# A change to a kernel

A Trainium2 kernel in Tile for eight cores. Each change is traced through the code before it is run; then its result is given, and at the end why.

## The reference

~~~python
import numpy as np
import jax
import jax.numpy as jnp
def _softmax(x, axis=-1):
    return jax.nn.softmax(x, axis=axis)
def _gelu(x):
    return jax.nn.gelu(x, approximate=True)
def _silu(x):
    return jax.nn.silu(x)
def _sigmoid(x):
    return jax.nn.sigmoid(x)
def _layernorm(x, axis=-1, eps=1e-05):
    m = jnp.mean(x, axis=axis, keepdims=True)
    v = jnp.var(x, axis=axis, keepdims=True)
    return (x - m) / jnp.sqrt(v + eps)
def _scatter_add(tgt, idx, src, axis=0):
    return tgt.at[idx].add(src)
def _segment_sum(src, seg, n):
    return jax.ops.segment_sum(src, seg, n)
kernel_name = 'mk_flamingo_gated_d1_seqx_r8_ebb956'
def setup_float32(seed: int=0):
    np.random.seed(seed)
    _w = jnp.asarray
    def _rec_inputs():
        import jax
        import jax.numpy as jnp
        _rk = jax.random.key(0)
        x = -0.0002928 + 1 * jax.random.normal(jax.random.fold_in(_rk, 1), (32, 100, 128), jnp.float32)
        _lenS = 100 - jax.random.randint(jax.random.fold_in(_rk, 7), (32,), 0, max(1, 100 // 4) + 1, jnp.int32)
        _lenS2 = 1444 - jax.random.randint(jax.random.fold_in(_rk, 8), (32,), 0, max(1, 1444 // 4) + 1, jnp.int32)
        _ctx_1024P = jax.random.normal(jax.random.fold_in(_rk, 11), (32, 16, 128), jnp.float32)
        _ctx_1024c = jax.random.dirichlet(jax.random.fold_in(_rk, 511), 0.3 * jnp.ones((16,), jnp.float32), (32, 1444))
        _ctx_1024t = jnp.einsum('bsk,bkd->bsd', _ctx_1024c, _ctx_1024P)
        _ctx_1024t = _ctx_1024t * jax.lax.rsqrt(jnp.mean(jnp.square(_ctx_1024t)) + 1e-12) * 0.953939
        ctx_1024 = -0.000292821 + 1.00034 * (_ctx_1024t + 0.3 * jax.random.normal(jax.random.fold_in(_rk, 611), (32, 1444, 128), jnp.float32))
        _g = jax.random.normal(jax.random.fold_in(_rk, 9001), (2, 1), jnp.float32)
        _g = jnp.sign(_g) * jnp.maximum(jnp.abs(_g), 1.0) + (_g == 0) * 1.0
        g_xattn = _g[0]
        g_ffn = _g[1]
        return (x, ctx_1024, g_xattn, g_ffn)
    x, ctx_1024, g_xattn, g_ffn = _rec_inputs()
    def _L0_xattn_setup():
        import jax, jax.numpy as jnp
        import numpy as np
        HIDDEN = 128
        HEADS = 16
        HEAD_DIM = HIDDEN // HEADS
        SCALE = 1.0 / np.sqrt(HEAD_DIM).astype(np.float32)
        key = jax.random.key(0)
        ks = jax.random.split(key, 8)
        b, t = (2, 256)
        x = jax.random.normal(ks[0], (b, t, HIDDEN), dtype=jnp.float32)
        context = x
        s = 0.02
        Wq = jax.random.normal(ks[1], (HIDDEN, HIDDEN), dtype=jnp.float32) * s
        Wk = jax.random.normal(ks[2], (HIDDEN, HIDDEN), dtype=jnp.float32) * s
        Wv = jax.random.normal(ks[3], (HIDDEN, HIDDEN), dtype=jnp.float32) * s
        Wo = jax.random.normal(ks[4], (HIDDEN, HIDDEN), dtype=jnp.float32) * s
        bo = jnp.zeros((HIDDEN,), dtype=jnp.float32)
        return {'x': x, 'context': context, 'Wq': Wq, 'Wk': Wk, 'Wv': Wv, 'Wo': Wo, 'bo': bo}
    _L0_xattn_all = _L0_xattn_setup()
    _L0_xattn_in = {k: v for k, v in _L0_xattn_all.items() if k in ('Wq', 'Wk', 'Wv', 'Wo', 'bo')}
    del _L0_xattn_all
    def _L0_ffn_setup():
        import jax, jax.numpy as jnp
        import numpy as np
        HIDDEN = 128
        NUM_EXPERTS = 8
        TOP_K = 2
        key = jax.random.key(0)
        k_x, k_r, k_w1, k_w2 = jax.random.split(key, 4)
        x = jax.random.normal(k_x, (4, 256, HIDDEN), dtype=jnp.float32)
        router_w = jax.random.normal(k_r, (NUM_EXPERTS, HIDDEN), dtype=jnp.float32) * HIDDEN ** (-0.5)
        w1 = jax.random.normal(k_w1, (NUM_EXPERTS, HIDDEN, 2 * HIDDEN), dtype=jnp.float32) * HIDDEN ** (-0.5)
        w2 = jax.random.normal(k_w2, (NUM_EXPERTS, 2 * HIDDEN, HIDDEN), dtype=jnp.float32) * (2 * HIDDEN) ** (-0.5)
        return {'x': x, 'router_w': router_w, 'w1': w1, 'w2': w2}
    _L0_ffn_all = _L0_ffn_setup()
    _L0_ffn_in = {k: v for k, v in _L0_ffn_all.items() if k in ('router_w', 'w1', 'w2')}
    del _L0_ffn_all
    return {'x': x, 'ctx_1024': ctx_1024, 'g_xattn': g_xattn, 'g_ffn': g_ffn, 'L0_xattn_Wq': _L0_xattn_in['Wq'], 'L0_xattn_Wk': _L0_xattn_in['Wk'], 'L0_xattn_Wv': _L0_xattn_in['Wv'], 'L0_xattn_Wo': _L0_xattn_in['Wo'], 'L0_xattn_bo': _L0_xattn_in['bo'], 'L0_ffn_router_w': _L0_ffn_in['router_w'], 'L0_ffn_w1': _L0_ffn_in['w1'], 'L0_ffn_w2': _L0_ffn_in['w2']}
def reference_float32(x, ctx_1024, g_xattn, g_ffn, L0_xattn_Wq, L0_xattn_Wk, L0_xattn_Wv, L0_xattn_Wo, L0_xattn_bo, L0_ffn_router_w, L0_ffn_w1, L0_ffn_w2):
    import jax
    import jax.numpy as jnp
    def _L0_xattn_ref(x, context, Wq, Wk, Wv, Wo, bo):
        import jax, jax.numpy as jnp
        import numpy as np
        HIDDEN = 128
        HEADS = 16
        HEAD_DIM = HIDDEN // HEADS
        SCALE = 1.0 / np.sqrt(HEAD_DIM).astype(np.float32)
        b, t, c = x.shape
        kv_t = context.shape[1]
        q = x @ Wq.T
        k = context @ Wk.T
        v = context @ Wv.T
        q = q.reshape(b, t, HEADS, HEAD_DIM).transpose(0, 2, 1, 3)
        k = k.reshape(b, kv_t, HEADS, HEAD_DIM).transpose(0, 2, 1, 3)
        v = v.reshape(b, kv_t, HEADS, HEAD_DIM).transpose(0, 2, 1, 3)
        scores = jnp.einsum('bhqd,bhkd->bhqk', q, k) * SCALE
        causal = jnp.tril(jnp.ones((t, kv_t), dtype=bool))
        scores = jnp.where(causal[None, None, :, :], scores, -jnp.inf)
        probs = jax.nn.softmax(scores, axis=-1)
        y = jnp.einsum('bhqk,bhkd->bhqd', probs, v)
        y = y.transpose(0, 2, 1, 3).reshape(b, t, c)
        return y @ Wo.T + bo
    def _L0_ffn_ref(x, router_w, w1, w2):
        import jax, jax.numpy as jnp
        import numpy as np
        HIDDEN = 128
        NUM_EXPERTS = 8
        TOP_K = 2
        bsz, seq, hidden = x.shape
        tokens = x.reshape(-1, hidden)
        logits = tokens @ router_w.T
        topk_vals, topk_idx = jax.lax.top_k(logits, TOP_K)
        weights = jax.nn.softmax(topk_vals, axis=-1)
        h = jnp.einsum('td,edf->etf', tokens, w1)
        h = jax.nn.gelu(h, approximate=False)
        out_all = jnp.einsum('etf,efd->etd', h, w2)
        out_ted = jnp.transpose(out_all, (1, 0, 2))
        gathered = jnp.take_along_axis(out_ted, topk_idx[:, :, None], axis=1)
        output = jnp.sum(weights[:, :, None] * gathered, axis=1)
        return output.reshape(bsz, seq, hidden)
    x = x + jnp.tanh(g_xattn[0]) * _L0_xattn_ref(_layernorm(x, axis=-1), ctx_1024, L0_xattn_Wq, L0_xattn_Wk, L0_xattn_Wv, L0_xattn_Wo, L0_xattn_bo)
    x = x + jnp.tanh(g_ffn[0]) * _L0_ffn_ref(_layernorm(x, axis=-1), L0_ffn_router_w, L0_ffn_w1, L0_ffn_w2)
    return x
_drawn_inputs = setup_float32
def setup_float32(seed=0):
    import zlib
    import numpy as np
    out = dict(_drawn_inputs(seed))
    spreads = {'L0_xattn_bo': (0.0, 0.1)}
    factors = {'L0_xattn_Wq': 8.0, 'L0_xattn_Wk': 8.0}
    for name, (base, spread) in spreads.items():
        noise = np.random.default_rng([zlib.crc32(name.encode()), seed]).standard_normal(out[name].shape)
        drawn = base * np.exp(spread * noise) if base else spread * noise
        out[name] = jnp.asarray(drawn.astype(out[name].dtype))
    for name, factor in factors.items():
        out[name] = (out[name] * factor).astype(out[name].dtype)
    return out
def setup_inputs():
    return {k: jnp.asarray(v).astype(jnp.bfloat16) for k, v in setup_float32(0).items()}
def reference(**inputs):
    out = reference_float32(**{k: v.astype(jnp.float32) for k, v in inputs.items()})
    return jax.tree.map(lambda v: v.astype(jnp.bfloat16), out)
~~~

## The kernel

This version passes the check below.

~~~python
import numpy as np
from concourse import bass, mybir
from concourse.libnrt import ArmIdentity
from concourse.replica_groups import get_dma_mask_from_physical
F32 = mybir.dt.float32
BF = mybir.dt.bfloat16
ALU = mybir.AluOpType
ACT = mybir.ActivationFunctionType
ENG = mybir.EngineType
CORES = ("core_a", "core_b", "hbm")
NB, T, D, E = 4, 100, 128, 8
NK = 448
def input_shard_spec():
    return {"x": (CORES, None, None), "ctx_1024": (CORES, None, None)}
def kernel(tc, ins, outs):
    nc = tc.nc
    x, ctx, out = ins["x"], ins["ctx_1024"], outs[0]
    SCALE = float(1.0 / np.sqrt(np.float32(8)))
    SHIFT = -30.0
    uid = [0]
    with (
        tc.sbuf_pool(name="sb", bufs=1) as sb,
        tc.psum_pool(name="ps", bufs=1) as ps,
        tc.manual_schedule(engines={ENG.PE, ENG.Activation, ENG.DVE, ENG.Pool, ENG.SP}),
    ):
        def bank(k, shape, dt=F32, nb=1):
            uid[0] += 1
            n = int(np.prod(shape[1:]))
            t = ps.tile(
                [128, nb * (512 if dt == F32 else 1024)], dt, offset=2048 * k, name=f"b{k}_{uid[0]}"
            )
            v = t[0 : shape[0], 0:n]
            if len(shape) == 3:
                v = v.rearrange("p (a b) -> p a b", a=shape[1])
            elif len(shape) == 4:
                v = v.rearrange("p (a b c) -> p a b c", a=shape[1], b=shape[2])
            return v
        def S(shape, dt, nm):
            return sb.tile(shape, dt, name=nm)
        xt = S([T, 2, 2, D], BF, "xt")
        nc.sync.dma_start(
            out=xt[:].rearrange("p h j d -> p h (j d)"),
            in_=x.rearrange("b t d -> (b t d)").rearrange("(h p f) -> p h f", h=2, p=T),
        )
        ct = S([T, 4, D], BF, "ct")
        nc.scalar.dma_start(
            out=ct[:].rearrange("q r d -> q (r d)"),
            in_=ctx[:, 0:T, :].rearrange("b (p r) d -> b p (r d)", r=4),
        )
        wa = {n: S([D, D], BF, "wa" + n) for n in ["Wk", "Wq", "Wv", "Wo"]}
        nc.sync.dma_start(out=wa["Wk"][:], in_=ins["L0_xattn_Wk"][:, :])
        nc.sync.dma_start(out=wa["Wq"][:], in_=ins["L0_xattn_Wq"][:, :])
        nc.scalar.dma_start(out=wa["Wv"][:], in_=ins["L0_xattn_Wv"][:, :])
        gs = S([T, 2], BF, "gs")
        nc.sync.dma_start(out=gs[:, 0:1], in_=ins["g_xattn"][:].partition_broadcast(T))
        nc.sync.dma_start(out=gs[:, 1:2], in_=ins["g_ffn"][:].partition_broadcast(T))
        bo = S([T, D], BF, "bo")
        nc.sync.dma_start(out=bo[:], in_=ins["L0_xattn_bo"][:].partition_broadcast(T))
        rw = S([E, D], BF, "rw")
        nc.sync.dma_start(out=rw[:], in_=ins["L0_ffn_router_w"][:, :])
        nc.sync.dma_start(out=wa["Wo"][:], in_=ins["L0_xattn_Wo"][:, :])
        w1s = S([D, E, 256], BF, "w1s")
        nc.sync.dma_start(out=w1s[:], in_=ins["L0_ffn_w1"].rearrange("e d f -> d e f"))
        w2s = S([128, E, 2, D], BF, "w2s")
        nc.sync.dma_start(
            out=w2s[:].rearrange("p e c d -> p e (c d)"),
            in_=ins["L0_ffn_w2"].rearrange("e (p c) d -> p e (c d)", c=2),
        )
        warm_in = S([128, 512], BF, "warm_in")
        nc.vector.memset(warm_in[:], 0.0)
        def warm(n, k, cols=512):
            w = bank(k, [128, cols])
            for _ in range(n):
                nc.tensor.matmul(w, warm_in[:, 0:128], warm_in[:, 0:cols], start=True, stop=True)
        scr = S([1, 2], F32, "scr")
        nc.vector.memset(scr[:], 0.0)
        nc.scalar.activation(scr[:, 1:2], scr[:, 0:1], ACT.Exp)
        identb = S([128, 128], BF, "identb")
        nc.gpsimd.memset(identb[:], 1.0)
        nc.gpsimd.affine_select(
            identb[:], identb[:], pattern=[[-1, 128]], compare_op=ALU.is_equal, fill=0.0, base=0, channel_multiplier=1
        )
        tri = S([128, 64], BF, "tri")
        nc.vector.memset(tri[:], 1.0)
        for hh in range(2):
            tv = tri[64 * hh : 64 * hh + 64, :]
            nc.gpsimd.affine_select(
                tv, tv, pattern=[[1, 64]], compare_op=ALU.is_ge, fill=0.0, base=0, channel_multiplier=-1
            )
        ntri = S([128, 36], BF, "ntri")
        nc.vector.memset(ntri[:], 0.0)
        for hh in range(2):
            tv = ntri[64 * hh : 64 * hh + 64, :]
            nc.gpsimd.affine_select(
                tv, tv, pattern=[[1, 36]], compare_op=ALU.is_ge, fill=-1e30, base=0, channel_multiplier=-1
            )
        hm3 = S([128, 4, 4], F32, "hm3")
        nc.vector.memset(hm3[:], 1.0)
        nc.gpsimd.affine_select(
            hm3[:], hm3[:], pattern=[[-32, 4], [-8, 4]], compare_op=ALU.is_ge, fill=0.0, base=0, channel_multiplier=1
        )
        nc.gpsimd.affine_select(
            hm3[:], hm3[:], pattern=[[32, 4], [8, 4]], compare_op=ALU.is_ge, fill=0.0, base=7, channel_multiplier=-1
        )
        sts = S([T, 4, 2, 9], F32, "sts")
        nc.vector.memset(sts[:], 0.0)
        nc.vector.memset(sts[:, :, :, 8:9], 128.0 * 1e-5)
        ones = S([T, 2], BF, "ones")
        nc.vector.memset(ones[:], 1.0)
        mhalf = S([T, 1], F32, "mhalf")
        nc.vector.memset(mhalf[:], -0.5)
        identf = S([128, 128], F32, "identf")
        nc.vector.tensor_copy(identf[:], identb[:])
        hm = S([128, 4], F32, "hm")
        nc.vector.tensor_reduce(
            hm[:], hm3[:].rearrange("p g j -> p j g"), axis=mybir.AxisListType.X, op=ALU.max
        )
        ctT = S([D, NK], BF, "ctT")
        nc.vector.memset(ctT[:, 400:NK], 0.0)
        vx = S([128, 4, 16, 9], BF, "vx")
        nc.vector.memset(vx[:, :, :, 8:9], 1.0)
        pA = [[S([128, 828], BF, f"pA{h}{g}") for g in range(2)] for h in range(2)]
        pB = [[S([128, 288], BF, f"pB{h}{g}") for g in range(2)] for h in range(2)]
        for h in range(2):
            for g in range(2):
                nc.vector.memset(pA[h][g][:, 800:828], 0.0)
        hTs = [S([128, 2, 428], BF, f"hT{i}") for i in range(5)]
        for i in range(5):
            nc.vector.memset(hTs[i][:, :, 400:428], 0.0)
        def ln_apply(dst, src, mv, rs):
            for j in range(2):
                nc.vector.tensor_scalar(
                    dst[:, j, :], src[:, j, :], mv[:, j, 0:1], rs[:, j : j + 1], ALU.subtract, ALU.mult
                )
        def ln_bn(src, i):
            for j in range(2):
                nc.vector.bn_stats(sts[:, i, j, 0:6], src[:, j, :])
        def ln_agg(i, nm=""):
            mv = S([T, 2, 2], F32, f"mv{i}{nm}")
            for j in range(2):
                nc.vector.bn_aggr(mv[:, j, :], sts[:, i, j, :])
            return mv
        def ln_pow(mv, i, nm=""):
            rs = S([T, 2], F32, f"rs{i}{nm}")
            nc.gpsimd.tensor_tensor(rs[:], mv[:, :, 1], mhalf[:].to_broadcast([T, 2]), ALU.pow)
            return mv, rs
        xc = [S([T, 2, D], BF, f"xc{h}") for h in range(2)]
        def ln_center(h, src, mv):
            for j in range(2):
                nc.vector.tensor_scalar(xc[h][:, j, :], src[:, j, :], mv[:, j, 0:1], None, ALU.subtract)
        def ln_scale(h, dst, rs):
            for j in range(2):
                nc.vector.tensor_scalar(dst[:, j, :], xc[h][:, j, :], rs[:, j : j + 1], None, ALU.mult)
        def wtrans(n, k, eng):
            p = bank(k, [128, D], BF)
            nc.tensor.transpose(p, wa[n][:], identb[:])
            w = S([128, D], BF, n + "T")
            eng(w[:], p)
            return w[:]
        qx = [S([128, 2, 4, T], BF, f"qx{h}") for h in range(2)]
        xn = [S([T, 2, D], BF, f"xn{h}") for h in range(2)]
        def query_T(h, copy):
            px = bank(6, [128, 2, T], BF)
            for j in range(2):
                nc.tensor.transpose(px[:, j, :], xn[h][:, j, :], identb[0:T, 0:T])
            xnT = S([128, 2 * T], BF, f"xnT{h}")
            copy(xnT[:].rearrange("p (t j) -> p j t", j=2), px)
            return xnT
        def q_mm(xnT, k):
            psq = bank(k, [128, 2, T])
            nc.tensor.matmul(psq.rearrange("p b t -> p (b t)"), WqT, xnT[:], start=True, stop=True)
            return psq
        warm(6, 7)
        pst = bank(0, [128, 4, T], BF)
        for r in range(4):
            nc.tensor.transpose(pst[:, r, :], ct[:, r, :], identb[0:T, 0:T])
        nc.scalar.copy(
            ctT[:, 0:400].rearrange("p (b q r) -> p r b q", b=4, r=4), pst.rearrange("p r (b q) -> p r b q", b=4)
        )
        ln_bn(xt[:, 0, :, :], 0)
        ln10 = ln_pow(ln_agg(0), 0)
        ln_bn(xt[:, 1, :, :], 1)
        mv1 = ln_agg(1)
        WkT = wtrans("Wk", 1, nc.vector.tensor_copy)
        ln11 = ln_pow(mv1, 1)
        selg = S([128, 4, 128], BF, "selg")
        nc.gpsimd.memset(selg[:], 1.0)
        nc.gpsimd.affine_select(
            selg[:], selg[:], pattern=[[-1, 4], [0, 128]], compare_op=ALU.is_equal, fill=0.0, base=-4,
            channel_multiplier=1,
        )
        WqT = wtrans("Wq", 2, nc.scalar.copy)
        psk = bank(4, [128, NK])
        nc.tensor.matmul(psk, WkT, ctT[:], start=True, stop=True)
        kT = S([128, NK], BF, "kT")
        nc.scalar.copy(kT[:], psk)
        ln_apply(xn[0], xt[:, 0, :, :], *ln10)
        xnT0 = query_T(0, nc.vector.tensor_copy)
        WvT = wtrans("Wv", 3, nc.scalar.copy)
        ln_apply(xn[1], xt[:, 1, :, :], *ln11)
        rst = S([E, 6], F32, "rst")
        rmv = S([E, 2], F32, "rmv")
        rwc = S([E, D], F32, "rwc")
        rwT = S([D, E], F32, "rwT")
        phg = S([T, 1], F32, "phg")
        warm(1, 7)
        q0a = q_mm(xnT0, 7)
        q0b = q_mm(xnT0, 2)
        psv = bank(5, [128, 2, 2, D])
        for hf in range(2):
            for ab in range(2):
                for bi in range(2):
                    k0 = (2 * hf + bi) * T + 64 * ab
                    nc.tensor.matmul(
                        psv[64 * bi : 64 * bi + 64, hf, ab, :], ctT[:, k0 : k0 + 64], WvT, start=True, stop=True
                    )
        for i in range(2):
            nc.vector.tensor_scalar(qx[0][:, :, i, :], q0a, hm[:, i : i + 1], None, ALU.mult)
        for i in range(2, 4):
            nc.scalar.mul(qx[0][:, :, i, :], q0b, hm[:, i : i + 1])
        xnT1 = query_T(1, nc.vector.tensor_copy)
        nc.vector.bn_stats(rst[:], rw[:])
        tg = S([T, 2], F32, "tg")
        nc.scalar.activation(tg[:], gs[:], ACT.Tanh)
        nc.scalar.copy(vx[:, :, :, 0:8], psv.rearrange("p h a (n d) -> p (h a) n d", d=8))
        def stile(k):
            uid[0] += 1
            return ps.tile([128, 2, 512], F32, offset=2048 * k, name=f"s{uid[0]}")
        def scores(h, gp, which, k):
            s = stile(k)
            for gi in range(2):
                g = 2 * gp + gi
                r = slice(32 * g, 32 * g + 32)
                if which == 1:
                    nc.tensor.matmul(
                        s[:, gi, 0:144].rearrange("p (j t) -> p j t", j=4), identb[:],
                        ntri[:].unsqueeze(1).to_broadcast([128, 4, 36]), start=True, stop=False,
                    )
            for gi in range(2):
                g = 2 * gp + gi
                r = slice(32 * g, 32 * g + 32)
                for bi in range(2):
                    k0 = (2 * h + bi) * T
                    o = slice(64 * bi, 64 * bi + 64)
                    if which == 0:
                        nc.tensor.matmul(
                            s[o, gi, 0:400], kT[r, k0 : k0 + 64],
                            qx[h][r, bi, :, :].rearrange("p j t -> p (j t)"), start=True, stop=True,
                        )
                    else:
                        nc.tensor.matmul(
                            s[o, gi, 0:144], kT[r, k0 + 64 : k0 + 128], qx[h][r, bi, :, 64:T],
                            start=False, stop=True,
                        )
            return s
        def expo(h, gp, which, s):
            n = 400 if which == 0 else 144
            p = (pA if which == 0 else pB)[h][gp]
            nc.scalar.activation(
                p[:, 0 : 2 * n].rearrange("p (g f) -> p g f", g=2), s[:, :, 0:n], ACT.Exp, scale=SCALE, bias=SHIFT
            )
        def mask(h, gp):
            v = pA[h][gp][:, 0:800].rearrange("p (g t) -> p g t", g=8)[:, :, 0:64]
            nc.vector.tensor_tensor(v, v, tri[:].unsqueeze(1).to_broadcast([128, 8, 64]), ALU.mult)
        def pv(h, gp, ab, y):
            for hh in range(8):
                hd = gp * 8 + hh
                for bi in range(2):
                    if ab == 0:
                        rr = slice(64 * bi, 64 * bi + 64)
                        nc.tensor.matmul(
                            y[:, bi, 9 * hd : 9 * hd + 9], pA[h][gp][rr, hh * T : hh * T + 128],
                            vx[rr, 2 * h, hd, :], start=(hd == 0), stop=False,
                        )
                    else:
                        rr = slice(64 * bi, 64 * bi + 36)
                        nc.tensor.matmul(
                            y[64:T, bi, 9 * hd : 9 * hd + 9], pB[h][gp][rr, hh * 36 : hh * 36 + 36],
                            vx[rr, 2 * h + 1, hd, :], start=False, stop=False,
                        )
        def pv_close(h, y):
            for bi in range(2):
                rr = slice(64 * bi, 64 * bi + 64)
                nc.tensor.matmul(
                    y[:, bi, 144:153], pA[h][0][rr, 0:128], vx[rr, 2 * h, 0, :], start=False, stop=True
                )
        rD = S([T, 2, 2, 16], F32, "rD")
        yn = [S([T, 2, D], BF, f"yn{h}") for h in range(2)]
        yT = [S([128, T, 2], BF, f"yT{h}") for h in range(2)]
        x1 = [S([T, 2, D], F32, f"x1{h}") for h in range(2)]
        x2 = [S([T, 2, D], BF, f"x2{h}") for h in range(2)]
        x2T = [S([128, 2, T], BF, f"x2T{h}") for h in range(2)]
        x1F = [S([128, 2, T], F32, f"x1F{h}") for h in range(2)]
        yv = lambda p: p[0:T, :, 0:144].rearrange("p b (h n) -> p b h n", n=9)
        def norm_a(h, pyf):
            nc.vector.reciprocal(rD[:, h, :, :], yv(pyf)[:, :, :, 8])
        def norm_b(h, pyf):
            nc.vector.tensor_tensor(
                yn[h][:].rearrange("p b (n d) -> p b n d", d=8), yv(pyf)[:, :, :, 0:8],
                rD[:, h, :, :].unsqueeze(3).to_broadcast([T, 2, 16, 8]), ALU.mult,
            )
        def y_T(h, k, copy):
            p = bank(k, [128, 2, T], BF)
            for bi in range(2):
                nc.tensor.transpose(p[:, bi, :], yn[h][:, bi, :], identb[0:T, 0:T])
            copy(yT[h][:].rearrange("p t j -> p (t j)"), p.rearrange("p b t -> p (b t)"))
        def wo(h, k):
            p = bank(k, [T, 2, D])
            for j in range(2):
                nc.tensor.matmul(p[:, j, :], yT[h][:, :, j], WoT, start=True, stop=True)
            return p
        def resid(h, p):
            nc.vector.scalar_tensor_tensor(x1[h][:], p, tg[:, 0:1], xb[:, h, :, :], ALU.mult, ALU.add)
        def x1_T(h, k, copy):
            p = bank(k, [128, 2, T])
            for j in range(2):
                nc.tensor.transpose(p[:, j, :], x1[h][:, j, :], identf[0:T, 0:T])
            copy(x1F[h][:], p)
        def x2_T(h, k, copy):
            p = bank(k, [128, 2, T], BF)
            for j in range(2):
                nc.tensor.transpose(p[:, j, :], x2[h][:, j, :], identb[0:T, 0:T])
            copy(x2T[h][:], p)
        rt = [dict(
            m8=S([T, 2, 8], F32, f"m8{h}"), dl=S([T, 2], F32, f"dl{h}"),
            th=S([T, 2], F32, f"th{h}"), s=S([T, 2, E], F32, f"s{h}"), q=S([T, 2, E], F32, f"q{h}"),
        ) for h in range(2)]
        bc = lambda ap: ap.to_broadcast([T, 2, E])
        def logits(h, k):
            lg = bank(k, [T, 2, E])
            for j in range(2):
                nc.tensor.matmul(lg[:, j, :], x1F[h][:, j, :], rwT[:], start=True, stop=True)
            return lg
        def router_a(h, lg, rs):
            r = rt[h]
            for j in range(2):
                nc.vector.max(r["m8"][:, j, :], lg[:, j, :])
            for j in range(2):
                nc.vector.tensor_scalar(
                    r["dl"][:, j : j + 1], r["m8"][:, j, 0:1], r["m8"][:, j, 1:2], rs[:, j : j + 1],
                    ALU.subtract, ALU.mult,
                )
        def router_q(h, lg):
            r = rt[h]
            nc.vector.tensor_tensor(r["s"][:], lg, bc(r["m8"][:, :, 1:2]), ALU.is_ge)
            nc.vector.tensor_tensor(r["q"][:], lg, bc(r["m8"][:, :, 0:1]), ALU.is_equal)
            nc.vector.scalar_tensor_tensor(r["q"][:], r["q"][:], 2.0, r["s"][:], ALU.mult, ALU.subtract)
        def router_pool(h, lg, rs):
            r = rt[h]
            tt = nc.gpsimd.tensor_tensor
            for j in range(2):
                nc.vector.max(r["m8"][:, j, :], lg[:, j, :])
            tt(r["dl"][:], r["m8"][:, :, 0], r["m8"][:, :, 1], ALU.subtract)
            tt(r["dl"][:], r["dl"][:], rs[:], ALU.mult)
            nc.vector.tensor_tensor(r["s"][:], lg, bc(r["m8"][:, :, 1:2]), ALU.is_ge)
            nc.vector.tensor_tensor(r["q"][:], lg, bc(r["m8"][:, :, 0:1]), ALU.is_equal)
            tt(r["q"][:], r["q"][:], r["q"][:], ALU.add)
            tt(r["q"][:], r["q"][:], r["s"][:], ALU.subtract)
        def router_pool2(h):
            r = rt[h]
            tt = nc.gpsimd.tensor_tensor
            tt(r["q"][:], r["q"][:], bc(r["th"][:].unsqueeze(2)), ALU.mult)
            tt(wg[h][:], r["q"][:], r["s"][:], ALU.add)
        def router_b(h):
            r = rt[h]
            nc.scalar.activation(r["th"][:], r["dl"][:], ACT.Tanh, scale=0.5)
        wgz = S([T, 2, 128], F32, "wgz")
        nc.gpsimd.memset(wgz[:], 0.0)
        wg = [S([T, 2, E], F32, "wg0")[:], wgz[:, :, 0:E]]
        def router_c(h):
            r = rt[h]
            for j in range(2):
                nc.vector.scalar_tensor_tensor(
                    wg[h][:, j, :], r["q"][:, j, :], r["th"][:, j : j + 1], r["s"][:, j, :], ALU.mult, ALU.add
                )
        wgT = S([128, 2 * T], BF, "wgT")
        gb = S([128, 4, 200], BF, "gb")
        def gate_T(k, copy):
            p = bank(k, [128, 2, T])
            for j in range(2):
                nc.tensor.transpose(p[:, j, :], wgz[:, j, :], identf[0:T, 0:T])
            copy(wgT[:], p.rearrange("p j t -> p (j t)"))
        def flag(k):
            p = bank(k, [128, 2])
            nc.tensor.matmul(p, flb[:].to_broadcast([T, 128]), ones[:], start=True, stop=True)
            nc.vector.tensor_copy(ob[0][:, 256:258], p[0:T])
        def gate_bc(i, k, copy):
            p = bank(k, [128, 2, 200])
            for e in range(2):
                nc.tensor.matmul(p[:, e, :], selg[:, 2 * i + e, :], wgT[:], start=True, stop=True)
            copy(gb[:, 2 * i : 2 * i + 2, :], p)
        def mm1(h, ep):
            p = stile(2 * (ep % 2))
            for ei in range(2):
                for c in range(2):
                    nc.tensor.matmul(
                        p[:, ei, c * 200 : c * 200 + 200],
                        w1s[:, 2 * ep + ei, :].rearrange("p (f c) -> p c f", c=2)[:, c, :],
                        x2T[h][:].rearrange("p j t -> p (j t)"),
                        start=True, stop=True,
                    )
            return p
        def gelu(u, p):
            nc.scalar.activation(hTs[u % 5][:, :, 0:400], p[:, :, 0:400], ACT.Gelu)
        def gate(u, i, n):
            v = hTs[u % 5][:, i % 2 : i % 2 + n, 0:400].rearrange("p e (c t) -> p e c t", c=2)
            g = gb[:, i : i + n, :].unsqueeze(2).to_broadcast([128, n, 2, 200])
            nc.vector.tensor_tensor(v, v, g, ALU.mult)
        def mm2g(u, pa, i):
            h, ep = units[u]
            for c in range(2):
                for j in range(2):
                    o = c * 200 + j * T
                    nc.tensor.matmul(
                        pa[:, j, :], hTs[u % 5][:, i, o : o + 128], w2s[:, 2 * ep + i, c, :],
                        start=False, stop=(u == 7 and i == 1 and c == 1 and j == 1),
                    )
        def mm2(u):
            h, ep = units[u]
            p = bank(4 + u % 2, [128, 2, 2, D])
            for ei in range(2):
                for j in range(2):
                    for c in range(2):
                        o = c * 200 + j * T
                        nc.tensor.matmul(
                            p[:, ei, j, :], hTs[u % 5][:, ei, o : o + 128], w2s[:, 2 * ep + ei, c, :],
                            start=(c == 0), stop=(c == 1),
                        )
            return p
        prod = [S([T, 2, 2, D], BF, f"prod{i}") for i in range(3)]
        ob = [S([T, 258 - 2 * h], BF, f"ob{h}") for h in range(2)]
        def comb(u, p):
            h, ep = units[u]
            w = wg[h][:, :, 2 * ep : 2 * ep + 2].rearrange("p j e -> p e j").unsqueeze(3)
            nc.vector.tensor_tensor(prod[u % 3][:], p[0:T], w.to_broadcast([T, 2, 2, D]), ALU.mult)
        def acc(u, pa):
            for ei in range(2):
                nc.tensor.matmul(
                    pa.rearrange("p j d -> p (j d)"), identb[0:T, :],
                    prod[u % 3][:, ei, :, :].rearrange("p j d -> p (j d)"),
                    start=(u % 4 == 0 and ei == 0), stop=(u == 3 and ei == 1),
                )
        def final(h, pa):
            nc.vector.scalar_tensor_tensor(
                ob[h][:, 0:256].rearrange("p (j d) -> p j d", j=2), pa[0:T], phg[:], x1[h][:], ALU.mult, ALU.add
            )
        every = [[S([T, 8, 258 - 2 * h], BF, f"every{i}{h}") for h in range(2)] for i in range(2)]
        outv = out.rearrange("b t d -> (b t d)").rearrange("(r h p f) -> h p r f", r=8, h=2, p=T)
        def send(i, h, only0=True):
            ev = every[i][h][:]
            with tc.collective(replica_groups=[list(range(8))], shared_outs=[ev], sems=1) as cc:
                (recv,) = cc.sems
                inc = cc.remote_dma_broadcast_einops(ev, ob[h][:], remote_sem=recv, repeat="R p f -> S p R f")
                cc.wait_inc(recv, inc, acquire=[ev])
            for arm in tc.SwitchCoreId([ENG.SP], n=128):
                if arm.logical % 8 == 0 or not only0:
                    nc.sync.dma_start(out=outv[h], in_=ev[:, :, 0:256])
        cuts = [slice(0, 36), slice(36, 68), slice(68, T)]
        def send_to_0():
            ev = every[0][1][:]
            n = 128
            place = {ArmIdentity(k, n=n).logical: ArmIdentity(k, n=n).pa for k in range(n)}
            masks = lambda to, r: get_dma_mask_from_physical(place[to + r].phys, place[to].phys)
            with tc.collective(replica_groups=[list(range(8))], shared_outs=[ev], sems=len(cuts)) as cc:
                for arm in tc.SwitchCoreId([ENG.Pool, ENG.SP], n=n):
                    r = arm.logical % 8
                    to = arm.logical - r
                    for recv, c in zip(cc.sems, cuts):
                        cc.remote_dma(
                            ev[c, r, :], ob[1][c, :], remote_sem=recv, pid=place[to].pnc,
                            routing_id=place[to].rid, dma_engine_mask=masks(to, r),
                        )
                    if r == 0:
                        inc = sum(bin(masks(to, q)).count("1") for q in range(8))
                        for recv, c in zip(cc.sems, cuts):
                            cc.wait_inc(recv, inc, acquire=[ev[c]])
                            nc.sync.dma_start(out=outv[1][c], in_=ev[c])
        def slow(h, k):
            neg = S([T, T], F32, f"neg{h}")
            nc.gpsimd.memset(neg[:], 0.0)
            nc.gpsimd.affine_select(
                neg[:], neg[:], pattern=[[-1, T]], compare_op=ALU.is_ge, fill=-1e30, base=0, channel_multiplier=1
            )
            sV = S([T, D], BF, f"sV{h}")
            sS = S([T, 4, T], F32, f"sS{h}")
            sP = S([T, 4, T], BF, f"sP{h}")
            sPT = S([T, 4, T], BF, f"sPT{h}")
            sm = S([T, 3, 4], F32, f"sm{h}")
            X = mybir.AxisListType.X
            for bi in range(2):
                k0 = (2 * h + bi) * T
                p = bank(k, [T, D])
                nc.tensor.matmul(p, ctT[:, k0 : k0 + T], WvT, start=True, stop=True)
                nc.vector.tensor_copy(sV[:], p)
                for g in range(4):
                    r = slice(32 * g, 32 * g + 32)
                    p = bank(k, [T, 4, T])
                    for i in range(4):
                        nc.tensor.matmul(
                            p[:, i, :], qx[h][r, bi, i, :], kT[r, k0 : k0 + T], start=True, stop=True
                        )
                    nc.vector.tensor_tensor(
                        sS[:], p, neg[:].unsqueeze(1).to_broadcast([T, 4, T]), ALU.add
                    )
                    nc.vector.tensor_reduce(sm[:, 0, :], sS[:], axis=X, op=ALU.max)
                    nc.vector.tensor_tensor(
                        sS[:], sS[:], sm[:, 0, :].unsqueeze(2).to_broadcast([T, 4, T]), ALU.subtract
                    )
                    nc.scalar.activation(sP[:], sS[:], ACT.Exp, scale=SCALE)
                    nc.vector.tensor_reduce(sm[:, 1, :], sP[:], axis=X, op=ALU.add)
                    nc.vector.reciprocal(sm[:, 2, :], sm[:, 1, :])
                    p = bank(k, [T, 4, T], BF)
                    for i in range(4):
                        nc.tensor.transpose(p[:, i, :], sP[:, i, :], identb[0:T, 0:T])
                    nc.vector.tensor_copy(sPT[:], p)
                    p = bank(k, [T, 4, 8])
                    for i in range(4):
                        c0 = (4 * g + i) * 8
                        nc.tensor.matmul(p[:, i, :], sPT[:, i, :], sV[:, c0 : c0 + 8], start=True, stop=True)
                    nc.vector.tensor_tensor(
                        yn[h][:, bi, 32 * g : 32 * g + 32].rearrange("p (n d) -> p n d", d=8), p,
                        sm[:, 2, :].unsqueeze(2).to_broadcast([T, 4, 8]), ALU.mult,
                    )
            y_T(h, k, nc.vector.tensor_copy)
            resid(h, wo(h, k))
            x1_T(h, k, nc.vector.tensor_copy)
            ln_bn(x1[h], 2 + h)
            mv, rs = ln_pow(ln_agg(2 + h, "s"), 2 + h, "s")
            ln_apply(x2[h], x1[h], mv, rs)
            x2_T(h, k, nc.vector.tensor_copy)
            lg = logits(h, k)
            router_a(h, lg, rs)
            router_b(h)
            router_q(h, lg)
            router_c(h)
            sH = S([128, 2, 200], BF, f"sH{h}")
            sA = S([T, 2, D], F32, f"sA{h}")
            for e in range(E):
                p = bank(k, [128, 2, 200])
                for c in range(2):
                    nc.tensor.matmul(
                        p[:, c, :], w1s[:, e, :].rearrange("p (f c) -> p c f", c=2)[:, c, :],
                        x2T[h][:].rearrange("p j t -> p (j t)"), start=True, stop=True,
                    )
                nc.scalar.activation(sH[:], p, ACT.Gelu)
                p = bank(k, [T, 2, D])
                for j in range(2):
                    for c in range(2):
                        nc.tensor.matmul(
                            p[:, j, :], sH[:, c, j * T : j * T + T], w2s[:, e, c, :], start=(c == 0), stop=(c == 1)
                        )
                for j in range(2):
                    w = wg[h][:, j, e : e + 1]
                    if e == 0:
                        nc.vector.tensor_scalar(sA[:, j, :], p[:, j, :], w, None, ALU.mult)
                    else:
                        nc.vector.scalar_tensor_tensor(sA[:, j, :], p[:, j, :], w, sA[:, j, :], ALU.mult, ALU.add)
            final(h, sA[:])
        warm(2, 3)
        a00 = scores(0, 0, 0, 0)
        expo(0, 0, 0, a00)
        a01 = scores(0, 1, 0, 2)
        expo(0, 1, 0, a01)
        q1 = q_mm(xnT1, 7)
        qs1 = S([128, 2, T], BF, "qs1")
        nc.vector.tensor_copy(qs1[:], q1)
        b00 = scores(0, 0, 1, 4)
        expo(0, 0, 1, b00)
        for i in range(4):
            nc.vector.tensor_scalar(qx[1][:, :, i, :], qs1[:], hm[:, i : i + 1], None, ALU.mult)
        warm(2, 6)
        b01 = scores(0, 1, 1, 0)
        expo(0, 1, 1, b01)
        pwo = bank(6, [128, D], BF)
        nc.tensor.transpose(pwo, wa["Wo"][:], identb[:])
        mask(0, 0)
        WoTt = S([128, D], BF, "WoT")
        WoT = WoTt[:]
        nc.vector.tensor_copy(WoT, pwo)
        mask(0, 1)
        bt = S([T, D], F32, "bt")
        xb = S([T, 2, 2, D], F32, "xb")
        nc.gpsimd.tensor_scalar(bt[:], bo[:], tg[:, 0:1], None, ALU.mult)
        nc.gpsimd.tensor_tensor(
            xb[:].rearrange("p h j d -> p (h j) d"), bt[:].unsqueeze(1).to_broadcast([T, 4, D]),
            xt[:].rearrange("p h j d -> p (h j) d"), ALU.add,
        )
        a10 = scores(1, 0, 0, 2)
        expo(1, 0, 0, a10)
        a11 = scores(1, 1, 0, 4)
        expo(1, 1, 0, a11)
        y0 = stile(6)
        pv(0, 0, 0, y0)
        pv(0, 1, 0, y0)
        pv(0, 0, 1, y0)
        pv(0, 1, 1, y0)
        pv_close(0, y0)
        b10 = scores(1, 0, 1, 0)
        expo(1, 0, 1, b10)
        b11 = scores(1, 1, 1, 2)
        expo(1, 1, 1, b11)
        nc.vector.bn_aggr(rmv[:], rst[:])
        nc.vector.tensor_scalar(phg[:], tg[:, 1:2], 0.5, None, ALU.mult)
        nc.vector.tensor_scalar(rwc[:], rw[:], rmv[:, 0:1], None, ALU.subtract)
        mask(1, 0)
        norm_a(0, y0)
        norm_b(0, y0)
        mask(1, 1)
        y_T(0, 7, nc.vector.tensor_copy)
        nc.scalar.activation(scr[:, 1:2], scr[:, 0:1], ACT.Gelu)
        y1 = stile(4)
        pv(1, 0, 0, y1)
        psr = bank(6, [128, E])
        nc.tensor.transpose(psr, rwc[:], identf[0:E, 0:E])
        nc.vector.tensor_copy(rwT[:], psr)
        o0 = wo(0, 0)
        resid(0, o0)
        pv(1, 1, 0, y1)
        pv(1, 0, 1, y1)
        x1_T(0, 7, nc.scalar.copy)
        pv(1, 1, 1, y1)
        pv_close(1, y1)
        ln_bn(x1[0], 2)
        mv20 = ln_agg(2)
        mv20, rs20 = ln_pow(mv20, 2)
        nm20 = S([T, 2], F32, "nm20")
        nc.vector.tensor_scalar(nm20[:], mv20[:, :, 0], -1.0, None, ALU.mult)
        for j in range(2):
            nc.scalar.activation(xc[0][:, j, :], x1[0][:, j, :], ACT.Identity, bias=nm20[:, j : j + 1])
        norm_a(1, y1)
        flk = S([T, 2, 64], F32, "flk")
        flm = S([T, 64], F32, "flm")
        rDf = rD[:].rearrange("p h b n -> p (h b n)")
        nc.gpsimd.tensor_scalar(flk[:, 0, :], rDf, 1e-33, None, ALU.is_ge)
        nc.gpsimd.tensor_scalar(flk[:, 1, :], rDf, 1e32, None, ALU.is_le)
        nc.gpsimd.tensor_tensor(flm[:], flk[:, 0, :], flk[:, 1, :], ALU.mult)
        norm_b(1, y1)
        lg0 = logits(0, 3)
        y_T(1, 1, nc.scalar.copy)
        ln_scale(0, x2[0], rs20)
        x2_T(0, 6, nc.scalar.copy)
        o1 = wo(1, 5)
        router_a(0, lg0, rs20)
        router_b(0)
        router_q(0, lg0)
        units = [(h, ep) for h in range(2) for ep in range(4)]
        pH = {}
        pH[0] = mm1(*units[0])
        gelu(0, pH[0])
        resid(1, o1)
        router_c(0)
        pH[1] = mm1(*units[1])
        gelu(1, pH[1])
        ln_bn(x1[1], 3)
        mv21 = ln_agg(3)
        mv21, rs21 = ln_pow(mv21, 3)
        x1_T(1, 7, nc.vector.tensor_copy)
        flb = S([T, 1], BF, "flb")
        n = 32
        while n > 1:
            nc.gpsimd.tensor_tensor(flm[:, 0:n], flm[:, 0:n], flm[:, n : 2 * n], ALU.mult)
            n //= 2
        nc.gpsimd.tensor_tensor(flb[:], flm[:, 0:1], flm[:, 1:2], ALU.mult)
        pa = [ps.tile([128, 2, D], F32, offset=2048 * (6 + h), name=f"pa{h}")[:] for h in range(2)]
        pW = {}
        pH[2] = mm1(*units[2])
        gelu(2, pH[2])
        ln_apply(x2[1], x1[1], mv21, rs21)
        pH[3] = mm1(*units[3])
        gelu(3, pH[3])
        pW[0] = mm2(0)
        x2_T(1, 7, nc.vector.tensor_copy)
        comb(0, pW[0])
        lg1 = logits(1, 6)
        lgs = S([T, 2, E], F32, "lgs")
        nc.scalar.copy(lgs[:], lg1)
        pH[4] = mm1(*units[4])
        gelu(4, pH[4])
        router_pool(1, lgs, rs21)
        router_b(1)
        router_pool2(1)
        pW[1] = mm2(1)
        comb(1, pW[1])
        pH[5] = mm1(*units[5])
        gelu(5, pH[5])
        acc(0, pa[0])
        pH[6] = mm1(*units[6])
        gelu(6, pH[6])
        pW[2] = mm2(2)
        comb(2, pW[2])
        pW[3] = mm2(3)
        comb(3, pW[3])
        gate_T(7, nc.scalar.copy)
        pH[7] = mm1(*units[7])
        gelu(7, pH[7])
        acc(1, pa[0])
        flag(5)
        gate_bc(0, 7, nc.scalar.copy)
        acc(2, pa[0])
        acc(3, pa[0])
        final(0, pa[0])
        send(0, 0)
        pW[4] = mm2(4)
        comb(4, pW[4])
        pW[5] = mm2(5)
        gate_bc(1, 7, nc.scalar.copy)
        for ei in range(2):
            for j in range(2):
                nc.scalar.mul(prod[2][:, ei, j, :], pW[5][0:T, ei, j, :], wg[1][:, j, 2 + ei : 3 + ei])
        gate(6, 0, 2)
        acc(4, pa[1])
        for i in range(2):
            mm2g(6, pa[1], i)
        gate(7, 2, 1)
        mm2g(7, pa[1], 0)
        acc(5, pa[1])
        gate(7, 3, 1)
        fls = S([1, 1], F32, "fls")
        fli = S([1, 1], mybir.dt.int32, "fli")
        nc.vector.tensor_reduce(fls[:], every[0][0][0:1, :, 256], axis=mybir.AxisListType.X, op=ALU.add)
        nc.vector.tensor_scalar(fli[:], fls[:], -8.0 * T, None, ALU.add)
        mm2g(7, pa[1], 1)
        final(1, pa[1])
        send_to_0()
        fv = nc.values_load(fli[0:1, 0:1], engines=[ENG.PE, ENG.Activation, ENG.DVE, ENG.Pool, ENG.SP])
        with tc.If(fv != 0, preferred_fallthrough_block=False):
            for h in range(2):
                slow(h, 6)
                send(1, h, False)
~~~

## The check

Each version is built for the chip and then run in the instruction-level simulator with its race detector on. The run must end, and the outputs must be finite and agree with the reference within bounds. A version can fail by a data race, a semaphore race, a deadlock, NaN or inf, wrong values, a read of memory that it has not written, or a refusal by the build. The simulator fills memory that was never written with NaN and refuses most reads of bytes that still belong to an earlier tile. Tile gives a tile its slot at its first write; tiles of one tag take their slots in the order in which the code first writes them, while other ready work may be reordered; a deadlock over slots is found when the kernel is built. The race detector takes semaphore waits and drains, with what follows from them, as order. Queue order serves between TensorE's matmuls and transposes, except in the row-tile case below; on another engine it does not order a compute instruction's write after an earlier compute instruction's read, whatever the distance. It also counts as data races, when nothing orders them, two engines on one PSUM bank and 32-partition quadrant, reads included; two matmuls from different row tiles of one tiling mode into one bank and quadrant; and two Pool instructions in which different Q7 cores both read or both write the same 16 partitions, the cores being counted from each operand's start partition. A wait on an engine's compute instruction covers its earlier compute instructions. Most reads of SBUF or PSUM bytes last written under another tensor's name are refused, padding included.

## Change 1, to the kernel above

~~~diff
--- before.py
+++ after.py
@@ -384,11 +384,13 @@
             p = bank(k, [128, 2])
             nc.tensor.matmul(p, flb[:].to_broadcast([T, 128]), ones[:], start=True, stop=True)
             nc.vector.tensor_copy(ob[0][:, 256:258], p[0:T])
-        def gate_bc(i, k, copy):
+        def gate_bc(i, k):
             p = bank(k, [128, 2, 200])
             for e in range(2):
                 nc.tensor.matmul(p[:, e, :], selg[:, 2 * i + e, :], wgT[:], start=True, stop=True)
-            copy(gb[:, 2 * i : 2 * i + 2, :], p)
+            return p
+        def gate_ev(i, p):
+            nc.scalar.copy(gb[:, 2 * i : 2 * i + 2, :], p)
         def mm1(h, ep):
             p = stile(2 * (ep % 2))
             for ei in range(2):
@@ -427,17 +429,17 @@
                             start=(c == 0), stop=(c == 1),
                         )
             return p
-        prod = [S([T, 2, 2, D], BF, f"prod{i}") for i in range(3)]
+        prod = [S([T, 2, 2, D], BF, f"prod{i}") for i in range(6)]
         ob = [S([T, 258 - 2 * h], BF, f"ob{h}") for h in range(2)]
         def comb(u, p):
             h, ep = units[u]
             w = wg[h][:, :, 2 * ep : 2 * ep + 2].rearrange("p j e -> p e j").unsqueeze(3)
-            nc.vector.tensor_tensor(prod[u % 3][:], p[0:T], w.to_broadcast([T, 2, 2, D]), ALU.mult)
+            nc.vector.tensor_tensor(prod[u][:], p[0:T], w.to_broadcast([T, 2, 2, D]), ALU.mult)
         def acc(u, pa):
             for ei in range(2):
                 nc.tensor.matmul(
                     pa.rearrange("p j d -> p (j d)"), identb[0:T, :],
-                    prod[u % 3][:, ei, :, :].rearrange("p j d -> p (j d)"),
+                    prod[u][:, ei, :, :].rearrange("p j d -> p (j d)"),
                     start=(u % 4 == 0 and ei == 0), stop=(u == 3 and ei == 1),
                 )
         def final(h, pa):
@@ -446,35 +448,35 @@
             )
         every = [[S([T, 8, 258 - 2 * h], BF, f"every{i}{h}") for h in range(2)] for i in range(2)]
         outv = out.rearrange("b t d -> (b t d)").rearrange("(r h p f) -> h p r f", r=8, h=2, p=T)
-        def send(i, h, only0=True):
+        cuts = [slice(0, 36), slice(36, 68), slice(68, T)]
+        def send_all(cc, recv, i, h):
             ev = every[i][h][:]
-            with tc.collective(replica_groups=[list(range(8))], shared_outs=[ev], sems=1) as cc:
-                (recv,) = cc.sems
-                inc = cc.remote_dma_broadcast_einops(ev, ob[h][:], remote_sem=recv, repeat="R p f -> S p R f")
-                cc.wait_inc(recv, inc, acquire=[ev])
+            inc = cc.remote_dma_broadcast_einops(ev, ob[h][:], remote_sem=recv, repeat="R p f -> S p R f")
+            cc.wait_inc(recv, inc, acquire=[ev])
             for arm in tc.SwitchCoreId([ENG.SP], n=128):
-                if arm.logical % 8 == 0 or not only0:
+                if arm.logical % 8 == 0:
                     nc.sync.dma_start(out=outv[h], in_=ev[:, :, 0:256])
-        cuts = [slice(0, 36), slice(36, 68), slice(68, T)]
-        def send_to_0():
+        def send_to_0(cc, recvs):
             ev = every[0][1][:]
             n = 128
             place = {ArmIdentity(k, n=n).logical: ArmIdentity(k, n=n).pa for k in range(n)}
             masks = lambda to, r: get_dma_mask_from_physical(place[to + r].phys, place[to].phys)
-            with tc.collective(replica_groups=[list(range(8))], shared_outs=[ev], sems=len(cuts)) as cc:
-                for arm in tc.SwitchCoreId([ENG.Pool, ENG.SP], n=n):
-                    r = arm.logical % 8
-                    to = arm.logical - r
-                    for recv, c in zip(cc.sems, cuts):
-                        cc.remote_dma(
-                            ev[c, r, :], ob[1][c, :], remote_sem=recv, pid=place[to].pnc,
-                            routing_id=place[to].rid, dma_engine_mask=masks(to, r),
-                        )
-                    if r == 0:
-                        inc = sum(bin(masks(to, q)).count("1") for q in range(8))
-                        for recv, c in zip(cc.sems, cuts):
-                            cc.wait_inc(recv, inc, acquire=[ev[c]])
-                            nc.sync.dma_start(out=outv[1][c], in_=ev[c])
+            for arm in tc.SwitchCoreId([ENG.Pool, ENG.SP], n=n):
+                r = arm.logical % 8
+                to = arm.logical - r
+                for recv, c in zip(recvs, cuts):
+                    cc.remote_dma(
+                        ev[c, r, :], ob[1][c, :], remote_sem=recv, pid=place[to].pnc,
+                        routing_id=place[to].rid, dma_engine_mask=masks(to, r),
+                    )
+                if r == 0:
+                    inc = sum(bin(masks(to, q)).count("1") for q in range(8))
+                    for recv, c in zip(recvs, cuts):
+                        cc.wait_inc(recv, inc, acquire=[ev[c]])
+                        nc.sync.dma_start(out=outv[1][c], in_=ev[c])
+        def collective(i, n):
+            outs_ = [every[i][h][:] for h in range(2)]
+            return tc.collective(replica_groups=[list(range(8))], shared_outs=outs_, sems=n)
         def slow(h, k):
             neg = S([T, T], F32, f"neg{h}")
             nc.gpsimd.memset(neg[:], 0.0)
@@ -693,37 +695,45 @@
         gate_T(7, nc.scalar.copy)
         pH[7] = mm1(*units[7])
         gelu(7, pH[7])
+        pW[4] = mm2(4)
+        comb(4, pW[4])
+        pg = [gate_bc(i, i) for i in range(2)]
+        gate_ev(0, pg[0])
+        pW[5] = mm2(5)
+        gate(6, 0, 2)
         acc(1, pa[0])
-        flag(5)
-        gate_bc(0, 7, nc.scalar.copy)
         acc(2, pa[0])
         acc(3, pa[0])
+        flag(4)
         final(0, pa[0])
-        send(0, 0)
-        pW[4] = mm2(4)
-        comb(4, pW[4])
-        pW[5] = mm2(5)
-        gate_bc(1, 7, nc.scalar.copy)
-        for ei in range(2):
-            for j in range(2):
-                nc.scalar.mul(prod[2][:, ei, j, :], pW[5][0:T, ei, j, :], wg[1][:, j, 2 + ei : 3 + ei])
-        gate(6, 0, 2)
+        exchange = collective(0, 1 + len(cuts))
+        cc = exchange.__enter__()
+        send_all(cc, cc.sems[0], 0, 0)
+        def mul5(ei):
+            for j in range(2):
+                nc.scalar.mul(prod[5][:, ei, j, :], pW[5][0:T, ei, j, :], wg[1][:, j, 2 + ei : 3 + ei])
+        gate_ev(1, pg[1])
+        mul5(0)
+        mul5(1)
         acc(4, pa[1])
         for i in range(2):
             mm2g(6, pa[1], i)
         gate(7, 2, 1)
         mm2g(7, pa[1], 0)
+        gate(7, 3, 1)
         acc(5, pa[1])
-        gate(7, 3, 1)
+        mm2g(7, pa[1], 1)
+        final(1, pa[1])
         fls = S([1, 1], F32, "fls")
         fli = S([1, 1], mybir.dt.int32, "fli")
         nc.vector.tensor_reduce(fls[:], every[0][0][0:1, :, 256], axis=mybir.AxisListType.X, op=ALU.add)
         nc.vector.tensor_scalar(fli[:], fls[:], -8.0 * T, None, ALU.add)
-        mm2g(7, pa[1], 1)
-        final(1, pa[1])
-        send_to_0()
+        send_to_0(cc, cc.sems[1:])
+        exchange.__exit__(None, None, None)
         fv = nc.values_load(fli[0:1, 0:1], engines=[ENG.PE, ENG.Activation, ENG.DVE, ENG.Pool, ENG.SP])
         with tc.If(fv != 0, preferred_fallthrough_block=False):
             for h in range(2):
                 slow(h, 6)
-                send(1, h, False)
+            with collective(1, 2) as cc:
+                for h in range(2):
+                    send_all(cc, cc.sems[h], 1, h)
~~~

### Trace

1. Hunks in order.
 - `gate_bc(i, k)` now returns its PSUM tile, and `gate_ev(i, p)` does the ScalarE copy into `gb[:, 2i:2i+2, :]`.
 - `prod` grows from 3 to 6 tiles. `comb` and `acc` index `prod[u]` in place of `prod[u % 3]`.
 - `send` becomes `send_all(cc, recv, i, h)`, with no collective of its own and a core-0-only output DMA. `cuts` moves up.
 - `send_to_0(cc, recvs)` also loses its collective. `collective(i, n)` shares both `every[i][h]`.
 - Tail: `mm2(4)`, `comb(4)`, both `gate_bc` calls (banks 0 and 1), `gate_ev(0)`, `mm2(5)` and `gate(6,0,2)` move ahead of `acc(1)`. `flag` moves from bank 5 to bank 4. One collective with 4 semaphores is entered by hand after `final(0)` and left after `send_to_0`. `mul5` writes `prod[5]`. The reduction of `every[0][0]` moves behind `final(1)`.
 - The slow branch runs both `slow(h, 6)` calls, then one collective with 2 semaphores.

2. Banks of `pg`. `gate_bc(i, i)` makes `bank(0, [128,2,200])` and `bank(1, ...)`, each a 512-column fp32 tile of 2048 bytes with 400 columns used. Who held banks 0 and 1 last? `mm1` takes `stile(2 * (ep % 2))`. Unit 6 is (1,2), so banks 0 and 1; unit 7 is (1,3), so banks 2 and 3. `gelu(6, pH[6])` reads unit 6 and is issued before the new matmuls. The new tiles overlap the released `pH[6]`, so Tile makes the first matmul into each bank wait for that gelu. No later `mm1` exists, and the slow branch uses bank 6. Closed.

3. Could PE write bank 1 while ScalarE reads bank 0? These are different banks, which the Trainium skill's PSUM page allows at the same time. Each `gate_bc` tile holds two `start=True` matmuls on columns 0:200 and 200:400. The second clears bits for the whole bank but no data, and nothing accumulates there. `gate_ev` reads exactly the 400 columns written.

4. Bank 4. `mm2(4)` uses `bank(4 + 4 % 2)`, so 4, after `comb(2, pW[2])`. `comb(4, pW[4])` on VectorE reads it. `flag(4)` comes later in the code, so its matmul waits for that read. `tensor_copy(ob[0][:, 256:258], p[0:T])` then reads two written columns. Bank 5: `mm2(5)` follows `comb(3)`, the reader of `pW[3]`, and the result stays until `mul5`. With `flag` gone from bank 5, nothing overwrites `pW[5]` in between. Closed.

5. Bank 7. `gate_T(7, ...)` writes and its ScalarE copy reads. The next use is `acc(4, pa[1])`, the first write of `pa[1]`, which waits for that copy. Bank 6 holds `pa[0]`: `acc(0)` has `start=True` on `ei == 0`, `acc(1)` to `acc(3)` add, and u=3 stops. The intervening `mm2` and `gate_bc` starts hit banks 4, 5, 0 and 1, so their zero regions leave bank 6 alone.

6. Accumulation order in `pa[1]`: `acc(4)` starts over all 128 rows and 256 columns. Then come `mm2g(6,0)`, `mm2g(6,1)`, `mm2g(7,0)`, `acc(5)` and `mm2g(7,1)`. Does `acc(5)` restart? 5 % 4 is 1, so no. The stop falls at u=7, i=1, c=1, j=1, the last matmul. `final(1)` reads `pa[0:T]` afterwards.

7. `prod` indices. `comb` runs for u = 0, 1, 2, 3, 4, and `mul5` fills `prod[5]` for ei 0 and 1, j 0 and 1, all T rows. `acc(u)` reads u = 0 to 5. Units 6 and 7 go through `mm2g`, so no index reaches 6. `mul5` takes its scale from `wg[1][:, j, 2+ei]`, experts 2 and 3 of unit (1,1). Correct.

8. `gb` and `hTs`. `gate_ev(0)` writes experts 4 and 5, since `selg` selects row 4+index. `gate(6,0,2)` reads `gb[:, 0:2]` on `hTs[1]`, after `gate_ev(0)`. `gate_ev(1)` writes `gb[:, 2:4]` before `gate(7,2,1)` and `gate(7,3,1)` on `hTs[2]`, halves 0 and 1. `mm2g(7,0)` reads half 0 and `mm2g(7,1)` half 1, each after its own gate. The read range ends at 300+128 = 428; columns 400:428 were zeroed at the start. `mm2(5)` reads `hTs[0]`, written by `gelu(5)`, with no later writer.

9. Is there a cycle between queues?
 - PE: `gate_T`, `mm1(7)`, `mm2(4)`, `gate_bc` twice, `mm2(5)`, `acc(1..3)`, flag, `acc(4)`, and so on.
 - ScalarE: `gate_T` copy, `gelu(7)`, `gate_ev(0)`, `gate_ev(1)`, `mul5`.
 - VectorE: `comb(4)`, `gate(6)`, flag copy, `final(0)`, `gate(7)` twice, `final(1)`, reduction.
 Each dependence points to an earlier line, so local compute has no cycle. `flb` is finished on Pool long before, and `wgT` before `gate_bc`.

10. First exchange. `ob[0]` has its two flag columns and its 256 result columns, both written by VectorE, before `send_all(cc, cc.sems[0], 0, 0)`. The wait is `cc.wait_inc(recv, inc, acquire=[ev])`, then SP's DMA. That DMA now sits inside the collective. Is a read before the exit ordered? The `acquire` names the whole `ev`, and it precedes both the SP read and the VectorE reduction; Tile tracks those as reads of acquired bytes. `send_to_0` already reads `ev[c]` inside its collective after the same kind of wait.

11. Second exchange. `shared_outs` covers `every[0][1]` from the entry on, so one ready handshake announces both buffers. Does anything local touch `every[0][1]` between entry and arrival? No line does. Three receive semaphores, `cc.sems[1:]`, pair with three `cuts`; `sems[0]` serves only the broadcast. Hence no increment of one transfer can satisfy the wait of the other. `inc` still sums the masks over eight senders.

12. Across cores: could the merged collective hang? Every core broadcasts before it waits on `sems[0]`, and core 0's three waits need only sends that follow each core's own `final(1)`. `final(1)` depends on compute alone. VectorE's reduction now stands after `final(1)`, so it cannot hold that back. The entry's and exit's internals are not printed; nothing printed makes one core wait on a later action of another.

13. Slow branch. Local `every[1]` buffers are fresh. `slow(0)` and `slow(1)` write `ob[0]` and `ob[1]`, then two sends use separate semaphores. The dropped `not only0` leaves the output to core 0, which also does both fast-path writes. The flag: each core's `flb` of ones sums to 100, exact in bf16; 8 × 100 − 800 = 0, so the branch is skipped on all cores when every reciprocal is in range.

14. Space: three more `prod` tiles add 3 × 1024 bytes per partition, small. Operands: `gate_ev` is a ScalarE PSUM read into bf16 SBUF and `mul5` likewise with a [T,1] scale; both are legal.

15. Weighing: no fault was found in banks, indices or semaphores. The riskiest new access is the VectorE read `every[0][0][0:1, :, 256]` inside the still-open collective, closed by `cc.wait_inc(recv, inc, acquire=[ev])`. The residual doubt is the long-open collective with compute inside it. The forecast is a pass.

Verdict before the run: it passes the check (chance of passing: 80 in 100).

### Result

The version passed the check.

## Why change 1 passed

A near version gave wrong values:

~~~text
AssertionError: relative error 2.064442e-01 > 2e-2
assert 0.20644421821704725 < 0.02
~~~

From that version to this one (the hunks that bear on the fault; 3 others are left out):

~~~diff
--- before.py
+++ after.py
@@ -430,15 +430,15 @@
                         )
             return p
-        prod = [S([T, 2, 2, D], BF, f"prod{i}") for i in range(3)]
+        prod = [S([T, 2, 2, D], BF, f"prod{i}") for i in range(6)]
         ob = [S([T, 258 - 2 * h], BF, f"ob{h}") for h in range(2)]
         def comb(u, p):
             h, ep = units[u]
             w = wg[h][:, :, 2 * ep : 2 * ep + 2].rearrange("p j e -> p e j").unsqueeze(3)
-            nc.vector.tensor_tensor(prod[u % 3][:], p[0:T], w.to_broadcast([T, 2, 2, D]), ALU.mult)
+            nc.vector.tensor_tensor(prod[u][:], p[0:T], w.to_broadcast([T, 2, 2, D]), ALU.mult)
         def acc(u, pa):
             for ei in range(2):
                 nc.tensor.matmul(
                     pa.rearrange("p j d -> p (j d)"), identb[0:T, :],
-                    prod[u % 3][:, ei, :, :].rearrange("p j d -> p (j d)"),
+                    prod[u][:, ei, :, :].rearrange("p j d -> p (j d)"),
                     start=(u % 4 == 0 and ei == 0), stop=(u == 3 and ei == 1),
                 )
~~~

The easiest place to break is the moved `comb(4, pW[4])`, which stands ahead of `acc(1, pa[0])`. Product 1 is then still unread when product 4 is written. The line that keeps this right is `prod[u]` over `range(6)` tiles: `comb(4)` writes `prod[4]`, `acc(1)` reads `prod[1]`, and `mul5` fills `prod[5]`.

The near version had `prod[u % 3]` with three tiles, and no hunk shown changes the tail order. 4 % 3 and 1 % 3 are both 1, so `comb(4)` replaced unit (0,1)'s product before `acc(1)` read it. The write is traced earlier and the read follows it, so this is ordered dataflow on the wrong data. That agrees with the message, a finite relative error of 2.064442e-01 and no race; the message names no buffer. `pa[0]` then summed unit (1,0)'s product in place of experts 2 and 3 of half 0. `acc(4)` still read the right data.

In the kernel before the change the three tiles sufficed because `acc(0)` stood before `comb(3)`, and `acc(1)`, `acc(2)` and `acc(3)` all stood before `comb(4)`. The rule comes from the code: a rotating tile must be read before its index returns. On a chip the near order would be equally wrong (not run).

The trace in hindsight. The forecast was right. Step 7 is nearest to the deciding point: it lists `prod` indices 0 to 5 and matches each writer with its reader. It never sets `comb(4)` against the later `acc(1)`, so it misses why three tiles no longer suffice, and step 15 names the `every[0][0]` read as riskiest instead. Step 9 lists `mm2(4)` ahead of `acc(1..3)` without drawing this.

Steps 10 and 12 treat `cc.wait_inc` as a wait; by default it only declares a count, and later accesses of the acquired bytes wait. Step 11's single handshake and step 12's entry and exit rested on unprinted internals. The pass settles the long-open collective in the simulator only; the slow branch's exchange is not shown to have run.

To carry over. When a producer is moved ahead of older consumers, recompute the rotating buffer's index for each write and check that every earlier product in that tile has already been read in code order.
